# A change to a kernel

A Trainium2 kernel in raw Bass. Each change is traced through the code before it is run; then its result is given, and at the end why.

## The inputs

From the reference program:

~~~python
kernel_name = 'mk_gnn_resnorm_d2_gnn_r8_a479c0'
~~~

The reference program's inputs, by name, type and shape:

~~~text
x: float32 [1024, 768]
src: int32 [16384]
dst: int32 [16384]
L0_gnn_W1: float32 [768, 6144]
L0_gnn_a_src1: float32 [8, 768]
L0_gnn_a_dst1: float32 [8, 768]
L0_gnn_b1: float32 [6144]
L0_gnn_W2: float32 [6144, 768]
L0_gnn_a_src2: float32 [1, 768]
L0_gnn_a_dst2: float32 [1, 768]
L0_gnn_b2: float32 [768]
L1_gnn_W1: float32 [768, 768]
L1_gnn_b1: float32 [768]
L1_gnn_W2: float32 [768, 768]
L1_gnn_b2: float32 [768]
~~~

## The kernel

This version passes the check below. Parts that the changes do not touch are left out, as marked.

~~~python
import concourse.bass as bass
from concourse import mybir
from contextlib import ExitStack
F32 = mybir.dt.float32
F32R = mybir.dt.float32r
BF16 = mybir.dt.bfloat16
F16 = mybir.dt.float16
I16 = mybir.dt.int16
I32 = mybir.dt.int32
ALU = mybir.AluOpType
ACT = mybir.ActivationFunctionType
AX = mybir.AxisListType
P = 128
N = 1024
NB = N // P
D = 768
FB = D // P
HC = D // 2
H = 8
E = 16384
ET = E // P
HALF = N // 2
# ... lines 23 to 32 left out
def split_products(nc, out, stationary, moving, first, last, grouped=True):
# ... lines 34 to 37 left out
def gnn_resnorm(nc, x, src, dst, gat_w1, gat_a_src1, gat_a_dst1, gat_b1, gat_w2, gat_a_src2, gat_a_dst2, gat_b2,
                gcn_w1, gcn_b1, gcn_w2, gcn_b2, out):
    ctx = ExitStack()
    def sem(name):
        return nc.alloc_semaphore(name=name)
    with ctx:
# ... lines 44 to 53 left out
        ident = sb("ident", [P, P], F32)
# ... lines 55 to 65 left out
        psum = ctx.enter_context(nc.psum_tensor("psum", [P, 8 * 512], F32))
        banks = [psum[:, 512 * i:512 * (i + 1)] for i in range(8)]
# ... lines 68 to 75 left out
        def put(name, offset, shape, dt):
            size = 2 if dt in (BF16, F16, I16) else 4
            for n in shape[1:]:
                size *= n
            assert FREE + offset + size <= SBUF_TO, name
            return nc.alloc_sbuf_tensor_at(name, shape, dt, offset=FREE + offset)
# ... lines 82 to 89 left out
WD = 64
NW = N // WD
TG = 8
FIRM = 8
SLOTS = FIRM + 2
EP = ET // 2
U = 2 * H
def graph_and_layers(nc, sem, put, psum, banks, t):
    countT, ident, ones, ones_r = t["countT"], t["ident"], t["ones"], t["ones_r"]
# ... lines 99 to 104 left out
    xTh = put("xTh", 0, [P, FB, N], F32R)
    xTl = put("xTl", 24576, [P, FB, N], F32R)
# ... lines 107 to 114 left out
    a_bc = [put(f"a_bc{i}", 157696 + 4096 * i, [P, 2, CW], F32) for i in range(2)]
    staged = [put(f"staged{i}", 165888 + 2048 * i, [P, NB, P], BF16) for i in range(2)]
# ... lines 117 to 130 stand in the diff
    pair_i = put("pair_i", early + 11264, [NW, P], I32)
    win_i = put("win_i", early + 11776, [P, NW], I32)
# ... lines 133 to 140 stand in the diff
    win_f = put("win_f", late + 3200, [P, NW], F32)
    lane = put("lane", late + 3264, [P, NB * WD], F16)
    zero_b = put("zero_b", late + 4288, [P, 512], BF16)
    span = put("span", late + 5312, [P, 2], F32)
    range_f = put("range_f", late + 5344, [NW, 4], F32)
    range_i = put("range_i", late + 5376, [NW, 2], I32)
# ... lines 147 to 203 left out
    edges_in, rows_ready, const_g, const_v, const_c = (sem(n) for n in ("edges_in", "rows_ready", "const_g", "const_v", "const_c"))
    x_in = [sem(f"x_in{i}") for i in range(2)]
    key_int, key_made, keyT_full, low_out, key_out = (sem(n) for n in ("key_int", "key_made", "keyT_full", "low_out", "key_out"))
    span_done, touch_full, range_done = sem("span_done"), sem("touch_full"), sem("range_done")
# ... lines 208 to 214 stand in the diff
    staged_done, staged_turned, deg_sum, mask_done = sem("staged_done"), sem("staged_turned"), sem("deg_sum"), sem("mask_done")
    mask_out = [sem(f"mask_out{i}") for i in range(2)]
# ... lines 217 to 223 left out
    logit_sum, logitT_full, logitT_done, logits_out = (sem(n) for n in ("logit_sum", "logitT_full", "logitT_done", "logits_out"))
# ... lines 225 to 243 left out
    conv_sync, conv_gpsimd, conv_scalar, conv_vector, conv_tensor = graph_convolution(
        nc, put, banks, t, list(hot_ready + hot_free), agg_full, x1_normed, x1_out, sx_hi, sx_lo, bank_free, c_hi, c_loops)
# ... lines 246 to 257 left out
              [(NB - 2, 0), (NB - 1, 0), (NB - 2, 1), (NB - 1, 1)]
    def logits2_by(b, k):
# ... lines 260 to 272 stand in the diff
        if q % 3 == 1:
            return [(2 * (q // 3), 1, 0, CW // 2), (2 * (q // 3) + 1, 0, CW // 2, CW)]
# ... lines 275 to 281 left out
    def saved_steps(engine, g):
        q = ((g + 1) * P - 1) // CW
# ... lines 284 to 292 stand in the diff
            def load_weights(q):
                sp.dma_start(wr[q % 2][:, :, :], gat_w1[:, q * CW:(q + 1) * CW].rearrange("(f p) c -> p f c", p=P)).then_inc(w_in[q % 2], 16)
            def load_vectors(q):
                for k, name in enumerate(("gat_a_src1", "gat_a_dst1")):
# ... lines 297 to 300 left out
            def load_row(v):
                h = v % H
                sp.dma_start(row_bc[:, :], logits_d[h * NB:(h + 1) * NB, :].rearrange("b p -> (b p)").partition_broadcast(P)).then_inc(row_in, 16)
            def save_exponents(v):
                sp.wait_ge(expo_step, 4 * v + 4)
                if v >= 1:
                    sp.wait_ge(expo_in, 16 * v)
                sp.dma_start(expo_d.rearrange("k p -> p k"), expo[:, :, :].rearrange("p k c -> p (k c)"), allow_slow_non_contiguous=True).then_inc(expo_saved, 16)
            def spread_exponents(v):
                sp.wait_ge(expo_saved, 16 * (v + 1))
                if v >= 1:
                    sp.wait_ge(e_done, NB * v)
                sp.dma_start(expo_bc[:, :, :].rearrange("p k n -> p (k n)"), expo_d.rearrange("k p -> (k p)").partition_broadcast(P)).then_inc(expo_in, 16)
            def save_logits(m):
                sp.wait_ge(logitT_done, m + 1)
                sp.dma_start(logits_d[2 * NB * m:2 * NB * (m + 1), :], logitT[:, :]).then_inc(logits_out, 16)
# ... lines 317 to 321 left out
            def load_second(g):
                if g >= 3:
                    sp.wait_ge(w2_lo, g - 2)
                h, k = (g // FB) % H, g % FB
# ... lines 326 to 341 stand in the diff
                    n = q * NB + b
# ... lines 343 to 345 left out
                    if q < QN - 2 and b == 0:
# ... lines 347 to 350 left out
                        load_weights(q + 2)
# ... lines 352 to 358 left out
                    if n == STEPS - 1:
                        spread_exponents(1)
# ... lines 361 to 363 left out
                    if (q, b - 1) in MASK_AT:
# ... lines 365 to 388 stand in the diff
                load_second(g)
            for u in range(U):
                w = u + 2
                if u == U - 1:
# ... lines 393 to 398 left out
                    for i, name in enumerate(("gat_a_src2", "gat_a_dst2")):
                        sp.dma_start(a2_bc[:, i, :], t[name].rearrange("a c -> (a c)").partition_broadcast(P)).then_inc(a2_in, 16)
                for k in range(FB):
# ... lines 402 to 427 left out
                    if k == (0 if u % H else 2) and w < U:
                        save_exponents(w)
                        if w + 1 < U:
                            if u == 0:
                                save_logits(3)
                                sp.wait_ge(logits_out, 64)
# ... lines 434 to 457 left out
        def _(pool):
            nc.gpsimd.iota(lane_i[:, :], pattern=[[1, NB * WD]], base=0, channel_multiplier=0).then_inc(const_g, 1)
            nc.gpsimd.iota(pair_i[:, :], pattern=[[1, EP], [0, 2]], base=0, channel_multiplier=0).then_inc(const_g, 1)
            nc.gpsimd.iota(win_i[:, :], pattern=[[WD, NW]], base=0, channel_multiplier=0).then_inc(const_g, 1)
            nc.gpsimd.memset(ident[:, :], 0.0).then_inc(const_g, 1)
            pool.wait_ge(const_g, 4)
# ... lines 464 to 475 stand in the diff
                i = (q + 1) % 2
                for f in range(FB):
                    pool.wait_ge(w_hi, FB * (q + 1) + f + 1)
                    nc.gpsimd.tensor_tensor(wl[i][:, f, :], wr[i][:, f, :], wh[i][:, f, :].bitcast(F32), ALU.subtract).then_inc(w_lo, 1)
# ... lines 480 to 489 left out
        def _(act):
            def weights_high(q, f):
                act.wait_ge(w_in[q % 2], 16 * (q // 2 + 1))
                nc.scalar.copy(wh[q % 2][:, f, :], wr[q % 2][:, f, :]).then_inc(w_hi, 1)
# ... lines 494 to 524 stand in the diff
                    act.wait_ge(h_saved[n % 4], 16 * (n // 4))
                nc.scalar.copy(st[n % 4][:, :, 0, :], banks[n % 6][:, :].rearrange("p (g c) -> p g c", g=4)).then_inc(main_hi, 1)
# ... lines 527 to 534 left out
            def weight_high(v, i):
# ... lines 536 to 538 left out
                elif i == 0 and v >= 2:
                    act.wait_ge(a_full, (v - 1) * FB)
                nc.scalar.copy(ph[v % 2][:, i, :], pf[:, i % 2, :]).then_inc(p_hi, 1)
            for q in range(QN):
                for b in range(NB):
# ... lines 544 to 547 left out
                        exponentials(0, b)
# ... lines 549 to 554 stand in the diff
                        weights_high(q + 1, b - 1)
                    if (q, b) in MASK_AT:
                        m = MASK_AT[(q, b)]
                        act.wait_ge(staged_turned, m + 1)
                        act.wait_ge(const_c, 3)
                        if m >= HNB + 2:
                            act.wait_ge(mask_out[m % 2], 16 * (m // 2))
# ... lines 562 to 571 stand in the diff
            def second_high(g):
# ... lines 573 to 575 left out
                elif g >= 3:
                    act.wait_ge(c_used, g - 2)
                nc.scalar.copy(w2h[:, g % 3, :], w2r[:, g % 3, :]).then_inc(w2_hi, 1)
# ... lines 579 to 590 left out
            def leave_direct(c):
                nc.scalar.copy(rows[c // 2][:, c % 2, 0:CW], direct(c)[:, :]).then_inc(rows_out, 1)
# ... lines 593 to 597 left out
            def leave_rest(i):
                act.wait_ge(rows_turned, 1)
                nc.scalar.copy(rows[i][:, :, CW:D], banks[1 + 3 * i][:, :].rearrange("p (c f) -> p c f", c=2)).then_inc(rows_out, 1)
# ... lines 601 to 722 left out
            for half in range(2):
                for i in range(NB + 1):
                    if i < NB:
                        if half == 1 and i == 0:
                            for k in range(2):
                                act.wait_ge(expo2_full, 3 + k)
                                nc.scalar.copy(expo_row[:, k, :], banks[7 - k][:, :]).then_inc(row_out, 1)
# ... lines 730 to 735 left out
                    if i >= 1:
# ... lines 737 to 739 left out
                        nc.scalar.copy(p2h[half][:, i - 1, :], pfb[:, (i - 1) % 2, :]).then_inc(p_hi, 1)
# ... lines 741 to 749 left out
        def _(dve):
            nc.vector.memset(zero_b[:, :], 0.0).then_inc(hot_free[0], SLOTS)
            nc.vector.memset(ones[:, :], 1.0).then_inc(const_c, 1)
            dve.wait_ge(const_c, 1)
            nc.vector.tensor_copy(ones_r[:, :], ones[:, :]).then_inc(hot_free[1], SLOTS)
            nc.vector.memset(unlinked[:, :], -NOT_LINKED).then_inc(const_c, 1)
            nc.vector.memset(minus_one[:, :], -1.0).then_inc(const_c, 1)
            dve.wait_ge(const_g, 3)
            nc.vector.tensor_copy(lane[:, :], lane_i[:, :]).then_inc(const_v, 1)
            nc.vector.tensor_copy(upto[:, :], pair_i[:, :]).then_inc(const_v, 1)
            nc.vector.tensor_copy(win_f[:, :], win_i[:, :]).then_inc(const_v, 1)
            dve.wait_ge(const_v, 3)
# ... lines 762 to 769 stand in the diff
            nc.vector.tensor_scalar(parts_i[:, 0, 1, :], edge_i[:, 0, :], 7, 6, ALU.logical_shift_right, ALU.logical_shift_left).then_inc(key_int, 1)
            nc.vector.tensor_scalar(parts_i[:, 1, 0, :], edge_i[:, 1, :], WD - 1, None, ALU.bitwise_and).then_inc(key_int, 1)
            dve.wait_ge(key_int, 1)
            nc.vector.tensor_copy(key_f[:, 1, :], parts_i[:, 1, 1, :]).then_inc(key_made, 1)
# ... lines 774 to 776 left out
            nc.vector.tensor_tensor(key_f[:, 0, :], parts_i[:, 0, 0, :], parts_i[:, 1, 0, :], ALU.add).then_inc(key_made, 1)
# ... lines 778 to 780 left out
            nc.vector.tensor_scalar(touch[:, 0, :], win_f[:, :], span[:, 0:1], float(-WD), ALU.subtract, ALU.is_gt).then_inc(span_done, 1)
            nc.vector.tensor_scalar(touch[:, 1, :], win_f[:, :], span[:, 1:2], None, ALU.is_le).then_inc(span_done, 1)
            dve.wait_ge(span_done, 4)
            nc.vector.tensor_tensor(touch[:, 0, :], touch[:, 0, :], touch[:, 1, :], ALU.mult).then_inc(span_done, 1)
            dve.wait_ge(keyT_full, 2)
            nc.vector.tensor_copy(keyT[:, 0:P], banks[6][:, 0:P]).then_inc(low_out, 1)
            dve.wait_ge(touch_full, 1)
            dve.wait_ge(const_v, 5)
            nc.vector.tensor_tensor(touchT[:, 0, :], banks[7][0:NW, 0:P], upto_end[0:NW, :], ALU.mult).then_inc(range_done, 1)
            nc.vector.tensor_tensor(touchT[:, 1, :], banks[7][0:NW, 0:P], upto[0:NW, :], ALU.mult).then_inc(range_done, 1)
# ... lines 791 to 794 left out
            nc.vector.tensor_scalar(range_f[:, 0:1], range_f[:, 0:1], FIRM / 2 + 1.0, -1.0, ALU.max, ALU.mult).then_inc(range_done, 1)
            dve.wait_ge(range_done, 5)
            nc.vector.tensor_scalar(range_f[:, 2:3], range_f[:, 0:1], float(EP), None, ALU.add).then_inc(range_done, 1)
            dve.wait_ge(range_done, 6)
            nc.vector.tensor_scalar(range_f[:, 3:4], range_f[:, 1:2], range_f[:, 2:3], FIRM / 2 + 1.0, ALU.subtract, ALU.max).then_inc(range_done, 1)
            dve.wait_ge(range_done, 7)
# ... lines 801 to 834 stand in the diff
                    dve.wait_ge(a_in[q % 2], 32 * (q // 2 + 1))
                dve.wait_ge(main_hi, n + 1)
                s = parts_before[n]
                for h, part, lo, hi in segments(q):
                    for k in range(2):
                        if s >= 2:
                            dve.wait_ge(part_sum, s - 1)
                        nc.vector.tensor_tensor_reduce(out=junk[:, s % 2, 0:hi - lo], in0=banks[n % 6][:, lo:hi], in1=a_bc[q % 2][:, k, lo:hi], scale=1.0,
                                                       scalar=0.0, op0=ALU.mult, op1=ALU.add,
                                                       accum_out=logit_parts[:, b, h, k, part:part + 1]).then_inc(part_sum, 1)
                        s += 1
            def logits_of(m):
                dve.wait_ge(part_sum, parts_before[3 * (m + 1) * NB])
                hs = slice(2 * m, 2 * m + 2)
# ... lines 849 to 852 left out
                nc.vector.tensor_scalar(src_logit02[:, hs, :], src_logit[:, hs, :], SLOPE, None, ALU.mult).then_inc(logit_sum, 1)
            def logits_turned(m, bank):
                dve.wait_ge(logitT_full, m + 1)
                if m >= 1:
                    dve.wait_ge(logits_out, 16 * m)
                nc.vector.tensor_copy(logitT[:, :], bank[0:2 * NB, 0:P]).then_inc(logitT_done, 1)
# ... lines 859 to 881 left out
            def weights(v, i):
# ... lines 883 to 890 left out
                nc.vector.scalar_tensor_tensor(out=pf[:, i % 2, :], in0=e1[:, i % 2, :], scalar=1.0,
                                               in1=countT[:, i, half * HALF:(half + 1) * HALF], op0=ALU.min, op1=ALU.mult).then_inc(p_full, 1)
            def weight_low(v, i):
                dve.wait_ge(p_hi, v * NB + i + 1)
                nc.vector.tensor_tensor(pl[v % 2][:, i, :], pf[:, i % 2, :], ph[v % 2][:, i, :].bitcast(F32), ALU.subtract).then_inc(p_lo, 1)
# ... lines 896 to 906 left out
            def sum_low(v):
                dve.wait_ge(sum_hi, v + 1)
                nc.vector.tensor_tensor(psum_l[:, :], psum_rows[:, :], psum_h[:, :].bitcast(F32), ALU.subtract).then_inc(sum_lo, 1)
            def second_low(g):
                dve.wait_ge(w2_hi, g + 1)
                nc.vector.tensor_tensor(w2l[:, g % 3, :], w2r[:, g % 3, :], w2h[:, g % 3, :].bitcast(F32), ALU.subtract).then_inc(w2_lo, 1)
            def inverse(v, bank):
# ... lines 914 to 916 left out
                nc.vector.reciprocal(rden[:, :], bank[:, :]).then_inc(rden_done, 1)
            for q in range(QN):
                for b in range(NB):
                    n = q * NB + b
                    logit_parts_of(q, b)
                    nc.vector.tensor_tensor(st[n % 4][:, :, 1, :], banks[n % 6][:, :].rearrange("p (g c) -> p g c", g=4),
# ... lines 923 to 944 stand in the diff
                        v = EXPONENTS_AT.index((q, b))
# ... lines 946 to 961 left out
            def average(g):
# ... lines 963 to 967 left out
                nc.vector.tensor_tensor(mean[:, g % 2, :], banks[6 + g % 2][:, :], rden[:, :], ALU.mult).then_inc(a_out, 1)
# ... lines 969 to 972 left out
            def head_low(g):
                dve.wait_ge(h_hi, g + 1)
                nc.vector.scalar_tensor_tensor(out=hl[:, g % 3, :], in0=he[:, g % 2, :], scalar=1.0, in1=hh[:, g % 3, :].bitcast(F32),
                                               op0=ALU.subtract, op1=ALU.subtract).then_inc(h_lo, 1)
# ... lines 977 to 1260 left out
            for c in range(HNB):
                loops_high(nc, ch, countT, ident, 0, c).then_inc(c_loops, 1)
# ... lines 1263 to 1272 left out
        def _(pe):
            pe.wait_ge(const_g, 5)
            for i in (1, 0):
                pe.wait_ge(key_made, 2 - i)
                nc.tensor.transpose(banks[6 - i][:, 0:P], key_f[:, i, :], ident[:, :]).then_inc(keyT_full, 1)
            pe.wait_ge(span_done, 5)
            nc.tensor.transpose(banks[7][0:NW, 0:P], touch[:, 0, :], ident[:, :]).then_inc(touch_full, 1)
            pe.wait_ge(rows_ready, 64)
            K = H * FB
            nc.tensor.transpose(banks[4][:, 0:K], rows_in[:, :], ident[0:K, 0:K])
            for i in range(3):
                last = nc.tensor.transpose(banks[4][:, 256 + i * FB:256 + (i + 1) * FB], small_in[:, i, :], ident[0:FB, 0:FB])
            last.then_inc(cols_full, 1)
            def turn_x(g):
# ... lines 1287 to 1343 stand in the diff
                    pe.wait_ge(w_lo, FB * q)
# ... lines 1345 to 1351 stand in the diff
                    if n == 0:
                        for part in (xTh, xTl):
                            for f in range(FB):
                                nc.tensor.matmul(banks[0][:, :], part[:, f, bs], wh[0][:, f, :], start=(part is xTh and f == 0), stop=False)
                        for f in range(FB):
                            pe.wait_ge(w0_lo, f + 1)
                            last = nc.tensor.matmul(banks[0][:, :], xTh[:, f, bs], wl[0][:, f, :], start=False, stop=(f == FB - 1))
                    for f in range(FB) if n else ():
# ... lines 1360 to 1365 stand in the diff
                        if m >= 1:
                            pe.wait_ge(mask_done, 2 * m)
                        for s in range(NB):
# ... lines 1369 to 1389 stand in the diff
                g = u * FB + k
                pe.wait_ge(hc_in[g % 3], 16 * (g // 3 + 1))
                if g == 0:
                    pe.wait_ge(logitT_done, 3)
                elif g == 1:
                    pe.wait_ge(dinvT_done, 1)
                elif k == 0:
# ... lines 1397 to 1406 left out
            def project_turned(u, k):
# ... lines 1408 to 1410 left out
                first, final = u % H == 0 and k == 0, u % H == H - 1 and k == FB - 1
                if first and u:
                    pe.wait_ge(rows_out, 10)
                for j in range(2):
                    fs = slice(CW + j * P, CW + (j + 1) * P)
                    last = split_products(nc, banks[1 + 3 * j][:, :], (w2h[:, g % 3, fs], w2l[:, g % 3, fs]), (hh[:, g % 3, :], hl[:, g % 3, :]),
                                          first, final, grouped=False)
                if final:
                    last.then_inc(turn_full, 1)
            def project_direct(u, k, blocks):
                g = u * FB + k
                first, final = u % H == 0 and k == 0, u % H == H - 1 and k == FB - 1
                for c in blocks:
                    bs = slice(c * P, (c + 1) * P)
                    last = split_products(nc, direct(c)[:, :], (hh[:, g % 3, bs], hl[:, g % 3, bs]), (w2h[:, g % 3, 0:CW], w2l[:, g % 3, 0:CW]),
                                          first, final, grouped=False)
# ... lines 1427 to 1574 left out
def graph_convolution(nc, put, banks, t, spare, x1_agg, x1_normed, x1_out, sx_hi, sx_lo, bank_free, ch_hi, ch_loops):
    countT, ident, dinv, gcn_bias1 = t["countT"], t["ident"], t["dinv"], t["gcn_bias1"]
# ... lines 1577 to 1648 left out
    def gpsimd(pool):
# ... lines 1650 to 1652 left out
        for i in range(NB):
            count = rows[:, i % HNB, 0:HALF]
# ... lines 1655 to 1679 left out
        for half in range(2):
# ... lines 1681 to 1725 left out
        for half in range(2):
# ... lines 1727 to 1806 left out
    def tensor(pe, many):
        pe.wait_ge(ch_hi, NB)
        pe.wait_ge(ch_loops, HNB)
        for group in ((0, 1, 2, 3), (4, 5)):
# ... lines 1811 to 1826 left out
            for f in group:
                nc.tensor.matmul(banks[f][:, :], xl[:, NB - 1, f * P:(f + 1) * P], ch[:, NB - 1, :], start=False, stop=True,
                                 skip_group_check=True).then_inc(y_full, 1)
        for half in range(2):
# ... lines 1831 to 1833 left out
            for f in range(FB) if half else ():
                bank = banks[f % 2]
# ... lines 1836 to 1931 left out
~~~

## The check

Each version is built for the chip and then run in the instruction-level simulator with its race detector on. The run must end, and the outputs must be finite and agree with the reference within bounds. A version can fail by a data race, a semaphore race, a deadlock, NaN or inf, wrong values, a read of memory that it has not written, or a refusal by the build. The simulator fills memory that was never written with NaN and refuses most reads of bytes that still belong to an earlier tile. The race detector takes semaphore waits and drains, with what follows from them, as order. Queue order serves between TensorE's matmuls and transposes, except in the row-tile case below; on another engine it does not order a compute instruction's write after an earlier compute instruction's read, whatever the distance. It also counts as data races, when nothing orders them, two engines on one PSUM bank and 32-partition quadrant, reads included; two matmuls from different row tiles of one tiling mode into one bank and quadrant; and two Pool instructions in which different Q7 cores both read or both write the same 16 partitions, the cores being counted from each operand's start partition. A wait on an engine's compute instruction covers its earlier compute instructions. Most reads of SBUF or PSUM bytes last written under another tensor's name are refused, padding included.

## Change 1, to the kernel above

~~~diff
--- before.py
+++ after.py
@@ -117,14 +117,14 @@
     lane_sums = put("lane_sums", 169984, [P, N], F32)
     ident_b = put("ident_b", 179200, [P, P], BF16)
     mask_late = put("mask_late", 174080, [P, 2, N], BF16)
-    hot_low = put("hot_low", 86016, [P, 2 * ET * P], BF16)
-    xr = put("xr", 118784, [P, NB, D], F32)
-    hot_key = [put("hot_key0", 143360, [P, SLOTS, NB * WD], BF16), put("hot_key1", 165888, [P, SLOTS, NB * WD], BF16)]
+    hot_key = [put("hot_key0", 86016, [P, SLOTS, NB * WD], BF16), put("hot_key1", 165888, [P, SLOTS, NB * WD], BF16)]
+    hot_low = [put("hot_low0", 96256, [P, P, SLOTS], BF16), put("hot_low1", 176128, [P, P, SLOTS], BF16)]
+    xr = put("xr", 102400, [P, NB, D], F32)
     early = 24576
     edge_i = put("edge_i", early, [P, 2, P], I32)
     parts_i = put("parts_i", early + 1024, [P, 2, 2, P], I32)
     lanes = put("lanes", 180224, [P, P, TG], I16)
-    key16 = put("key16", 182272, [P, P], I16)
+    key16 = put("key16", 182272, [P, 2 * P], I16)
     rows_in = put("rows_in", early + 7168, [H * FB, P], F32)
     small_in = put("small_in", early + 7680, [FB, 3, P], F32)
     lane_i = put("lane_i", early + 9216, [P, NB * WD], I32)
@@ -133,8 +133,7 @@
     touchT = put("touchT", early + 12288, [NW, 2, P], F32)
     late = 184320
     key_f = put("key_f", late, [P, 2, P], F32)
-    neg_ident = put("neg_ident", 177152, [P, P], F32R)
-    keyT = put("keyT", late + 5408, [P, 2 * P], F32)
+    keyT = put("keyT", 182784, [P, 2 * P], F32)
     upto = put("upto", late + 2048, [NW, P], F32)
     upto_end = put("upto_end", late + 2560, [NW, P], F32)
     touch = put("touch", late + 3072, [P, 2, NW], F32)
@@ -208,7 +207,6 @@
     low_hot, lanes_made = sem("low_hot"), sem("lanes_made")
     hot_ready = [sem(f"hot_ready{w}") for w in range(NW)]
     hot_free = [sem(f"hot_free{w}") for w in range(NW)]
-    x_less = sem("x_less")
     count_full, count_out = sem("count_full"), sem("count_out")
     cols_full, cols_done = sem("cols_full"), sem("cols_done")
     x_turned, x_hi, x_lo = sem("x_turned"), sem("x_hi"), sem("x_lo")
@@ -260,13 +258,19 @@
         return LOGITS2.index((b, k)) + 1
     STEPS = QN * NB
     XG = 2 * FB
-    XA = 4
-    BLOCK_AT = {(b // 2, 1 + 4 * (b % 2)): b for b in range(NB)}
-    MASK_AT = {(b // 2, 3 + 4 * (b % 2)): b for b in range(NB)}
-    LOGITS_AT = {3 * m + 4: m for m in range(3)}
-    SUMS_AT = [(1, 2), (1, 6), (2, 2), (2, 6)]
+    X_AFTER = {0: range(FB, FB + 4), 1: range(FB + 4, XG)}
+    HOT_A = {2 * w + 1: w for w in range(NW)}
+    HOT_B = {2 * w + 2: w for w in range(NW)}
+    COUNT_AFTER = {2 * w + 4: w for w in range(NW)}
+    QM = 5
+    BLOCK_AT = {(QM + b // 2, 1 + 4 * (b % 2)): b for b in range(NB)}
+    MASK_AT = {(QM + b // 2, 3 + 4 * (b % 2)): b for b in range(NB)}
+    TURN_AT = {(4, 4): 0, (9, 2): 1, (10, 4): 2}
+    TURNED_AT = {(4, 5): 0, (9, 3): 1, (10, 6): 2}
+    SAVE_AT = {(4, 7): 0, (9, 5): 1, (11, 0): 2}
+    SUMS_AT = [(5, 2), (5, 6), (6, 2), (6, 6)]
     DEG_PARTS = len(SUMS_AT)
-    EXPONENTS_AT = [(5, 4), (6, 4), (9, 4)]
+    EXPONENTS_AT = [(7, 1), (8, 1), (10, 5)]
     def segments(q):
         if q % 3 == 0:
             return [(2 * (q // 3), 0, 0, CW)]
@@ -284,9 +288,9 @@
         for i in range(4):
             engine.wait_ge(h_saved[i], 16 * (2 * q + 2))
     def x_bank(g):
-        return banks[g % 4]
-    def count_bank(j):
-        return banks[4 + j % 4]
+        return banks[g if g < FB else (6, 7, 4, 5, 6, 7)[g - FB]]
+    def count_bank(w):
+        return banks[6 + w % 2]
     with nc.Block() as block:
         @block.sync
         def _(sp):
@@ -326,16 +330,12 @@
                 sp.dma_start(w2r[:, g % 3, :], gat_w2[h * D + k * P:h * D + (k + 1) * P, :]).then_inc(w2_in[g % 3], 16)
             sp.dma_start(edge_i[:, 0, :], t["src"].rearrange("(t p) -> t p", p=P)).then_inc(edges_in, 16)
             sp.dma_start(edge_i[:, 1, :], t["dst"].rearrange("(t p) -> t p", p=P)).then_inc(edges_in, 16)
-            sp.dma_start(rows_in[:, :], t["gat_b1"].rearrange("(k p) -> k p", p=P)).then_inc(rows_ready, 16)
-            for i, name in enumerate(("gat_a_src2", "gat_a_dst2")):
-                sp.dma_start(small_in[:, i, :], t[name].rearrange("a (k p) -> (a k) p", p=P)).then_inc(rows_ready, 16)
-            sp.dma_start(small_in[:, 2, :], t["gcn_b1"].rearrange("(k p) -> k p", p=P)).then_inc(rows_ready, 16)
             for i in range(2):
                 sp.dma_start(xr[:, i * HNB:(i + 1) * HNB, :], x[i * HALF:(i + 1) * HALF, :].rearrange("(b p) f -> p b f", p=P)).then_inc(x_in[i], 16)
-            load_weights(0)
+                if i == 0:
+                    load_weights(0)
             load_vectors(0)
             load_vectors(1)
-            sp.wait_ge(x_turned, XG)
             load_weights(1)
             for q in range(QN):
                 for b in range(NB):
@@ -365,24 +365,25 @@
                         save_mask(MASK_AT[(q, b - 1)])
                     if b == 0 and (q - 1, NB - 1) in MASK_AT:
                         save_mask(MASK_AT[(q - 1, NB - 1)])
-                    if q in LOGITS_AT and b == 5:
-                        save_logits(LOGITS_AT[q])
-                    if (q, b) == (5, 0):
+                    if (q, b) in SAVE_AT:
+                        save_logits(SAVE_AT[(q, b)])
+                    if (q, b) == (5, 1):
+                        sp.wait_ge(count_out, NW)
                         sp.wait_ge(logits_out, 16)
                         load_row(0)
-                    if (q, b) == (5, 3):
+                    if (q, b) == (7, 4):
+                        save_exponents(0)
+                        load_row(1)
+                    if (q, b) == (7, 7):
+                        spread_exponents(0)
+                    if (q, b) == (8, 4):
+                        save_exponents(1)
+                    if (q, b) == (10, 0):
+                        sp.wait_ge(logits_out, 32)
+                        load_row(2)
+                    if (q, b) == (10, 4):
                         sp.wait_ge(dinvT_done, 1)
                         sp.dma_start(dinv_d, dinvT[:, :]).then_inc(dinv_out, 16)
-                    if (q, b) == (5, 6):
-                        save_exponents(0)
-                        load_row(1)
-                    if (q, b) == (6, 3):
-                        spread_exponents(0)
-                    if (q, b) == (6, 6):
-                        save_exponents(1)
-                    if (q, b) == (8, 0):
-                        sp.wait_ge(logits_out, 32)
-                        load_row(2)
             for i in range(4):
                 sp.wait_ge(h_saved[i], 16 * STEPS // 4)
             for g in range(3):
@@ -464,12 +465,13 @@
             nc.gpsimd.affine_select(out=ident[:, :], in_=ident[:, :], compare_op=ALU.not_equal, fill=1.0, base=0,
                                     pattern=[[-1, P]], channel_multiplier=1).then_inc(const_g, 1)
             nc.gpsimd.iota(lanes[:, :, :], pattern=[[1, P], [0, TG]], base=0, channel_multiplier=0).then_inc(lanes_made, 1)
-            pool.wait_ge(count_out, NW)
-            for done in hot_ready + hot_free:
-                pool.sem_clear(done)
             for q in range(QN - 1):
-                for b in (2 * q, 2 * q + 1):
-                    if b < NB:
+                if q == QM:
+                    pool.wait_ge(count_out, NW)
+                    for done in hot_ready + hot_free:
+                        pool.sem_clear(done)
+                for b in (2 * (q - QM), 2 * (q - QM) + 1):
+                    if 0 <= b < NB:
                         if b >= 2:
                             pool.wait_ge(staged_turned, b - 1)
                         nc.gpsimd.tensor_copy(staged[b % 2][:, :, :], countT[:, :, b * P:(b + 1) * P]).then_inc(staged_done, 1)
@@ -494,31 +496,26 @@
             def x_high(g):
                 act.wait_ge(x_turned, g + 1)
                 nc.scalar.copy(xTh[:, g % FB, (g // FB) * HALF:(g // FB + 1) * HALF], x_bank(g)[:, :]).then_inc(x_hi, 1)
-            def x_low(g):
-                act.wait_ge(x_less, g + 1)
-                nc.scalar.copy(xTl[:, g % FB, (g // FB) * HALF:(g // FB + 1) * HALF], x_bank(g)[:, :]).then_inc(x_lo, 1)
+            nc.scalar.dma_start(rows_in[:, :], t["gat_b1"].rearrange("(k p) -> k p", p=P)).then_inc(rows_ready, 16)
+            for i, name in enumerate(("gat_a_src2", "gat_a_dst2")):
+                nc.scalar.dma_start(small_in[:, i, :], t[name].rearrange("a (k p) -> (a k) p", p=P)).then_inc(rows_ready, 16)
+            nc.scalar.dma_start(small_in[:, 2, :], t["gcn_b1"].rearrange("(k p) -> k p", p=P)).then_inc(rows_ready, 16)
             act.wait_ge(keyT_full, 1)
-            nc.scalar.copy(key16[:, :], banks[5][:, 0:P]).then_inc(key_out, 1)
+            nc.scalar.copy(key16[:, 0:P], banks[5][:, 0:P]).then_inc(key_out, 1)
             act.wait_ge(cols_full, 1)
             nc.scalar.copy(ident_b[:, :], ident[:, :]).then_inc(cols_done, 1)
             nc.scalar.copy(bias1[:, :], banks[4][:, 0:H * FB]).then_inc(cols_done, 1)
             nc.scalar.copy(a2_cols[:, :, :], banks[4][:, 256:256 + 2 * FB].rearrange("p (k c) -> p c k", k=2)).then_inc(cols_done, 1)
             nc.scalar.copy(gcn_bias1[:, :], banks[4][:, 256 + 2 * FB:256 + 3 * FB]).then_inc(cols_done, 1)
-            for half in range(2):
-                for g in range(half * XA, half * XA + XA):
-                    x_high(g)
-                act.wait_ge(range_done, 9)
-                for g in range(half * XA, half * XA + XA):
-                    x_low(g)
-            for w in range(NW):
+            for g in range(FB):
+                if g == 0:
+                    act.wait_ge(key_made, 2)
+                x_high(g)
+            for f in range(FB):
+                weights_high(0, f)
+            def count_leaves(w):
                 act.wait_ge(count_full, w + 1)
                 nc.scalar.copy(countT[:, :, w * WD:(w + 1) * WD], count_bank(w)[:, :].rearrange("p (s d) -> p s d", s=NB)).then_inc(count_out, 1)
-                if w < XA:
-                    x_high(2 * XA + w)
-                if 1 <= w <= XA:
-                    x_low(2 * XA + w - 1)
-                if w in range(2, 2 + FB):
-                    weights_high(0, w - 2)
             def main_high(n):
                 act.wait_ge(main_full, n + 1)
                 if n >= 4:
@@ -549,6 +546,11 @@
                     main_high(q * NB + b)
                     if q == QN - 1 and b >= 1:
                         weight_high(0, b - 1)
+                    if q == 0 and b in X_AFTER:
+                        for g in X_AFTER[b]:
+                            x_high(g)
+                    if q * NB + b in COUNT_AFTER:
+                        count_leaves(COUNT_AFTER[q * NB + b])
                     if q + 1 < QN and 1 <= b <= FB:
                         if b == 1 and q >= 1:
                             act.wait_ge(main_full, q * NB)
@@ -562,10 +564,10 @@
                         for i in range(2):
                             nc.scalar.activation(mask_of(m)[:, i * 512:(i + 1) * 512], banks[6 + i][:, :], ACT.Relu, bias=unlinked[:, 0:1],
                                                  scale=NOT_LINKED).then_inc(mask_done, 1)
-                    if (q, b) == (4, 6):
+                    if (q, b) == (9, 6):
                         act.wait_ge(deg_step, 3)
                         nc.scalar.activation(deg[:, :], deg[:, :], ACT.Sqrt).then_inc(root_done, 1)
-                    if (q, b) == (5, 2):
+                    if (q, b) == (10, 2):
                         act.wait_ge(dinvT_full, 1)
                         nc.scalar.copy(dinvT[:, :], banks[7][0:NB, 0:P]).then_inc(dinvT_done, 1)
             weight_high(0, NB - 1)
@@ -762,8 +764,6 @@
             nc.vector.tensor_scalar(upto_end[:, :], upto[:, :], -1.0, float(EP), ALU.mult, ALU.add).then_inc(const_v, 1)
             dve.wait_ge(const_v, 4)
             nc.vector.tensor_scalar(upto[:, :], upto[:, :], 1.0, None, ALU.add).then_inc(const_v, 1)
-            dve.wait_ge(const_g, 5)
-            nc.vector.tensor_scalar(neg_ident[:, :], ident[:, :], -1.0, None, ALU.mult).then_inc(const_c, 1)
             dve.wait_ge(edges_in, 32)
             nc.vector.tensor_scalar(parts_i[:, 1, 1, :], edge_i[:, 0, :], P - 1, None, ALU.bitwise_and).then_inc(key_int, 1)
             nc.vector.tensor_scalar(parts_i[:, 0, 0, :], edge_i[:, 1, :], 6, 9, ALU.logical_shift_right, ALU.logical_shift_left).then_inc(key_int, 1)
@@ -801,34 +801,39 @@
             nc.vector.tensor_scalar(range_f[:, 2:3], range_f[:, 2:3], 2.0, None, ALU.mult).then_inc(range_done, 1)
             dve.wait_ge(range_done, 8)
             nc.vector.tensor_copy(range_i[:, :], range_f[:, 2:4]).then_inc(range_done, 1)
-            dve.wait_ge(key_out, 1)
-            dve.wait_ge(lanes_made, 1)
-            for j in range(ET // TG):
-                nc.vector.tensor_tensor(hot_low[:, 0:P * ET].rearrange("p (l t) -> p l t", t=ET)[:, :, j * TG:(j + 1) * TG], lanes[:, :, :],
-                                        key16[:, j * TG:(j + 1) * TG].unsqueeze(1).to_broadcast([P, P, TG]), ALU.is_equal).then_inc(low_hot, 1)
-            dve.wait_ge(range_done, 9)
-            dve.wait_ge(low_out, 1)
-            first = dve.value_load(range_i[0:1, 0:1], min_val=0, max_val=ET - SLOTS)
-            pairs = dve.value_load(range_i[0:1, 1:2], min_val=FIRM // 2 + 1, max_val=EP)
-            for w in range(NW):
+            def x_low(g):
+                dve.wait_ge(x_hi, g + 1)
+                ns = slice((g // FB) * HALF, (g // FB + 1) * HALF)
+                nc.vector.tensor_tensor(xTl[:, g % FB, ns], x_bank(g)[:, :], xTh[:, g % FB, ns].bitcast(F32), ALU.subtract).then_inc(x_lo, 1)
+            def hot_some(w, first, js):
+                for j in js:
+                    nc.vector.tensor_scalar(hot_key[w % 2][:, j, :], lane[:, :], keyT[:, bass.ds(first + j, 1)], float(-NB * WD * w),
+                                            ALU.subtract, ALU.is_equal).then_inc(hot_ready[w], 1)
+            def hot_begin(w, first):
                 if w >= 2:
                     dve.wait_ge(count_full, w - 1)
-                for j in range(FIRM):
-                    nc.vector.tensor_scalar(hot_key[w % 2][:, j, :], lane[:, :], keyT[:, bass.ds(first + j, 1)], float(-NB * WD * w),
-                                            ALU.subtract, ALU.is_equal).then_inc(hot_ready[w], 1)
-                    if j == 4 and w + 1 < NW:
-                        next_first = dve.value_load(range_i[w + 1:w + 2, 0:1], min_val=0, max_val=ET - SLOTS)
-                if w + 1 < NW:
-                    next_pairs = dve.value_load(range_i[w + 1:w + 2, 1:2], min_val=FIRM // 2 + 1, max_val=EP)
+                nc.vector.tensor_tensor(hot_low[w % 2][:, :, 0:FIRM], lanes[:, :, :],
+                                        key16[:, bass.ds(first, FIRM)].unsqueeze(1).to_broadcast([P, P, FIRM]), ALU.is_equal).then_inc(hot_ready[w], 1)
+                hot_some(w, first, range(FIRM // 2))
+            def hot_end(w, first):
+                hot_some(w, first, range(FIRM // 2, FIRM))
+                pairs = dve.value_load(range_i[w:w + 1, 1:2], min_val=FIRM // 2 + 1, max_val=EP)
                 with dve.Fori(FIRM // 2, pairs) as q:
+                    dve.wait_ge(hot_free[w], q * 2 + 2)
+                    nc.vector.tensor_tensor(hot_low[w % 2][:, :, FIRM:SLOTS], lanes[:, :, 0:2],
+                                            key16[:, bass.ds(q * 2 + first, 2)].unsqueeze(1).to_broadcast([P, P, 2]), ALU.is_equal).then_inc(hot_ready[w], 1)
                     for j in range(2):
-                        dve.wait_ge(hot_free[w], q * 2 + (j + 1))
                         nc.vector.tensor_scalar(hot_key[w % 2][:, FIRM + j, :], lane[:, :], keyT[:, bass.ds(q * 2 + first + j, 1)], float(-NB * WD * w),
                                                 ALU.subtract, ALU.is_equal).then_inc(hot_ready[w], 1)
-                first, pairs = next_first, next_pairs
+            for g in range(FB):
+                x_low(g)
             for f in range(FB):
                 dve.wait_ge(w_hi, f + 1)
                 nc.vector.tensor_tensor(wl[0][:, f, :], wr[0][:, f, :], wh[0][:, f, :].bitcast(F32), ALU.subtract).then_inc(w0_lo, 1)
+            dve.wait_ge(range_done, 9)
+            dve.wait_ge(low_out, 1)
+            dve.wait_ge(key_out, 1)
+            dve.wait_ge(lanes_made, 1)
             def logit_parts_of(q, b):
                 n = q * NB + b
                 if b == 0:
@@ -923,22 +928,32 @@
                                             st[n % 4][:, :, 0, :].bitcast(F32), ALU.subtract).then_inc(main_lo, 1)
                     if q % 3 == 2 and b == NB - 1 and q < QN - 1:
                         logits_of(q // 3)
-                    if q in LOGITS_AT and b == 3:
-                        logits_turned(LOGITS_AT[q], banks[6])
+                    if q == 0 and b in X_AFTER:
+                        for g in X_AFTER[b]:
+                            x_low(g)
+                    if n in HOT_B:
+                        hot_end(HOT_B[n], first)
+                    if n in HOT_A:
+                        w = HOT_A[n]
+                        first = dve.value_load(range_i[w:w + 1, 0:1], min_val=0, max_val=ET - SLOTS)
+                        hot_begin(w, first)
+                    if (q, b) in TURNED_AT:
+                        logits_turned(TURNED_AT[(q, b)], banks[6])
                     if (q, b) in SUMS_AT:
+                        dve.wait_ge(count_out, NW)
                         ts = slice(SUMS_AT.index((q, b)) * N // DEG_PARTS, (SUMS_AT.index((q, b)) + 1) * N // DEG_PARTS)
                         nc.vector.tensor_reduce(lane_sums[:, ts], countT[:, :, ts].rearrange("p s n -> p n s"), AX.X, ALU.add).then_inc(deg_sum, 1)
-                    if (q, b) == (4, 5):
+                    if (q, b) == (9, 5):
                         dve.wait_ge(deg_sum, DEG_PARTS + 1)
                         nc.vector.tensor_scalar(deg[:, :], banks[7][:, 0:NB], 1.0, None, ALU.add).then_inc(deg_step, 1)
                         dve.wait_ge(deg_step, 1)
                         nc.vector.tensor_scalar(many[:, 0:NB], deg[:, :], EXACT_COUNT, None, ALU.is_gt).then_inc(deg_step, 1)
                         dve.wait_ge(deg_step, 2)
                         nc.vector.tensor_reduce(many[:, NB:NB + 1], many[:, 0:NB], AX.X, ALU.add).then_inc(deg_step, 1)
-                    if (q, b) == (4, 7):
+                    if (q, b) == (9, 7):
                         dve.wait_ge(root_done, 1)
                         nc.vector.reciprocal(dinv[:, :], deg[:, :]).then_inc(dinv_done, 1)
-                    if (q, b) == (5, 2):
+                    if (q, b) == (10, 2):
                         dve.wait_ge(many_full, 1)
                         nc.vector.tensor_copy(many_i[0:1, 0:1], banks[6][0:1, 0:1]).then_inc(many_done, 1)
                     if (q, b) in EXPONENTS_AT:
@@ -1287,57 +1302,38 @@
                 f, half = g % FB, g // FB
                 if f == 0:
                     pe.wait_ge(x_in[half], 16)
-                if g >= 4:
+                if g == 4:
+                    pe.wait_ge(cols_done, 4)
+                if g == 5:
+                    pe.wait_ge(key_out, 1)
+                if g == FB:
+                    pe.wait_ge(low_out, 1)
+                    pe.wait_ge(range_done, 2)
+                if g >= FB + 4:
                     pe.wait_ge(x_lo, g - 3)
                 for j in range(4):
                     last = nc.tensor.matmul(x_bank(g)[:, j * P:(j + 1) * P], xr[:, 4 * half + j, f * P:(f + 1) * P], ident[:, :],
-                                            start=(j == 0), stop=False, is_transpose=True, skip_group_check=True)
+                                            start=(j == 0), stop=(j == 3), is_transpose=True, skip_group_check=True)
                 last.then_inc(x_turned, 1)
-            def lessen_x(g):
-                f, half = g % FB, g // FB
-                pe.wait_ge(x_hi, g + 1)
-                nc.tensor.matmul(x_bank(g)[:, :], neg_ident[:, :], xTh[:, f, half * HALF:(half + 1) * HALF],
-                                 start=False, stop=True, skip_group_check=True).then_inc(x_less, 1)
-            pe.wait_ge(low_out, 1)
-            pe.wait_ge(key_out, 1)
-            pe.wait_ge(const_c, 4)
-            for half in range(2):
-                for g in range(half * XA, half * XA + XA):
-                    turn_x(g)
-                if half == 0:
-                    pe.wait_ge(range_done, 9)
-                    first = pe.value_load(range_i[0:1, 0:1], min_val=0, max_val=ET - SLOTS)
-                    pairs = pe.value_load(range_i[0:1, 1:2], min_val=FIRM // 2 + 1, max_val=EP)
-                for g in range(half * XA, half * XA + XA):
-                    lessen_x(g)
-            pe.wait_ge(cols_done, 4)
-            pe.wait_ge(low_hot, ET // TG)
-            for w in range(NW):
+            def count(w, pairs):
                 bank = count_bank(w)
-                if w >= 4:
-                    pe.wait_ge(count_out, w - 3)
+                if w >= 2:
+                    pe.wait_ge(count_out, w - 1)
                 for j in range(FIRM):
-                    pe.wait_ge(hot_ready[w], j + 1)
-                    mm = nc.tensor.matmul(bank[:, :], hot_low[:, bass.ds(first + j, P, ET)], hot_key[w % 2][:, j, :],
+                    pe.wait_ge(hot_ready[w], j + 2)
+                    mm = nc.tensor.matmul(bank[:, :], hot_low[w % 2][:, :, j], hot_key[w % 2][:, j, :],
                                           start=(j == 0), stop=False, skip_group_check=True)
                     if j == 0 and 2 <= w + 1 < NW:
                         mm.then_inc(hot_free[w + 1], SLOTS)
-                    if j == 4 and w + 1 < NW:
-                        next_first = pe.value_load(range_i[w + 1:w + 2, 0:1], min_val=0, max_val=ET - SLOTS)
-                if w + 1 < NW:
-                    next_pairs = pe.value_load(range_i[w + 1:w + 2, 1:2], min_val=FIRM // 2 + 1, max_val=EP)
                 with pe.Fori(FIRM // 2, pairs) as q:
                     for j in range(2):
-                        pe.wait_ge(hot_ready[w], q * 2 + (j + 1))
-                        nc.tensor.matmul(bank[:, :], hot_low[:, bass.ds(q * 2 + first + j, P, ET)], hot_key[w % 2][:, FIRM + j, :],
+                        pe.wait_ge(hot_ready[w], q * 3 + (j - 1))
+                        nc.tensor.matmul(bank[:, :], hot_low[w % 2][:, :, FIRM + j], hot_key[w % 2][:, FIRM + j, :],
                                          start=False, stop=False, skip_group_check=True).then_inc(hot_free[w], 1)
-                first, pairs = next_first, next_pairs
                 nc.tensor.matmul(bank[:, 0:P], zero_b[:, 0:P], zero_b[:, 0:P], start=False, stop=True, skip_group_check=True).then_inc(count_full, 1)
-                if w < XA:
-                    turn_x(2 * XA + w)
-                if 1 <= w <= XA:
-                    lessen_x(2 * XA + w - 1)
-            pe.wait_ge(x_lo, XG)
+            for g in range(FB):
+                turn_x(g)
+            pe.wait_ge(x_lo, FB)
             pe.wait_ge(w_hi, FB)
             for q in range(QN):
                 if q >= 1:
@@ -1345,7 +1341,7 @@
                 for b in range(NB):
                     n = q * NB + b
                     if n == 4:
-                        pe.wait_ge(count_out, NW)
+                        pe.wait_ge(x_lo, XG)
                     if n >= 6:
                         pe.wait_ge(main_lo, n - 5)
                     bs = slice(b * P, (b + 1) * P)
@@ -1360,6 +1356,14 @@
                         last = split_products(nc, banks[n % 6][:, :], (xTh[:, f, bs], xTl[:, f, bs]), (wh[q % 2][:, f, :], wl[q % 2][:, f, :]),
                                               f == 0, f == FB - 1)
                     last.then_inc(main_full, 1)
+                    if n in X_AFTER:
+                        for g in X_AFTER[n]:
+                            turn_x(g)
+                    if n + 1 in COUNT_AFTER:
+                        w = COUNT_AFTER[n + 1]
+                        pairs = pe.value_load(range_i[w:w + 1, 1:2], min_val=FIRM // 2 + 1, max_val=EP)
+                    if n in COUNT_AFTER:
+                        count(COUNT_AFTER[n], pairs)
                     if (q, b) in BLOCK_AT:
                         m = BLOCK_AT[(q, b)]
                         pe.wait_ge(staged_done, m + 1)
@@ -1369,21 +1373,23 @@
                             last = nc.tensor.matmul(banks[6 + s // 4][:, (s % 4) * P:(s % 4 + 1) * P], staged[m % 2][:, s, :], ident_b[:, :],
                                                     start=True, stop=True)
                         last.then_inc(staged_turned, 1)
-                    if (q, b) == (4, 0):
+                    if (q, b) == (9, 0):
                         pe.wait_ge(mask_done, 2 * NB)
                         pe.wait_ge(deg_sum, DEG_PARTS)
                         for i in range(NB):
                             last = nc.tensor.matmul(banks[7][:, i:i + 1], lane_sums[:, i * P:(i + 1) * P], ones[:, 0:1], start=True, stop=True)
                         last.then_inc(deg_sum, 1)
-                    if q in LOGITS_AT and b == 1:
-                        m = LOGITS_AT[q]
+                    if (q, b) in TURN_AT:
+                        m = TURN_AT[(q, b)]
                         pe.wait_ge(logit_sum, 3 * m + 3)
-                        if m == 1:
+                        if m == 0:
+                            pe.wait_ge(count_out, NW)
+                        elif m == 2:
                             pe.wait_ge(many_done, 1)
                         nc.tensor.transpose(banks[6][0:2 * NB, 0:P], src_logit[:, 2 * m:2 * m + 2, :].rearrange("p h b -> p (h b)"), ident[:, :]).then_inc(logitT_full, 1)
-                    if (q, b) == (5, 1):
+                    if (q, b) == (10, 1):
                         pe.wait_ge(dinv_done, 1)
-                        pe.wait_ge(logitT_done, 1)
+                        pe.wait_ge(logitT_done, 2)
                         nc.tensor.transpose(banks[7][0:NB, 0:P], dinv[:, :], ident[:, :]).then_inc(dinvT_full, 1)
                         nc.tensor.matmul(banks[6][0:1, 0:1], many[:, NB:NB + 1], ones[:, 0:1], start=True, stop=True).then_inc(many_full, 1)
             def gather(u, k):
~~~

### Trace

1. Hunks in order.
- Allocations: `hot_low` becomes two [P, P, SLOTS] buffers. `hot_key0`, `xr` and `keyT` move, `key16` doubles and `neg_ident` goes.
- `x_less` goes.
- Schedule tables: counting windows move between main steps n=4..34. Blocks and masks move to q=5..8. The logit turns move to (4,4), (9,2), (10,4).
- `x_bank` uses banks 0-5, then 6,7,4,5,6,7. `count_bank` uses banks 6 and 7.
- SP: the small loads move away, the `x_turned` wait before `load_weights(1)` is dropped, and saves and row loads are rescheduled.
- Pool: the `count_out` wait and `sem_clear` move to q=5.
- ACT: takes the small DMAs, `x_high` for g<6, and `count_leaves`.
- DVE: `x_low` by subtraction, `hot_begin`/`hot_end`, and new places for the logit copies and sums.
- PE: `turn_x` with stop, `count`, and the new turn and block points.

2. Space. `hot_key0` is 86016..96256, `hot_low0` 96256..98816, `xr` 102400..126976. `hot_key1` is 165888..176128, `hot_low1` 176128..178688, before `ident_b` at 179200. `lanes` ends at 182272, `key16` at 182784, `keyT` at 183808, below `late` = 184320. These are disjoint. The places of `wr`, `wh`, `wl` and `st` are left out, so overlap with them cannot be decided here.

3. Does `x_low` overwrite early tensors still being read? g=0 writes 24576..26624, over `edge_i` and part of `parts_i`. ACT waits `key_made` 2 before `x_high(0)`, DVE waits `x_hi`, and DVE has waited `span_done` 4, so those reads are complete. No fault there.

4. PSUM during the x turns. g=4 waits `cols_done` 4 for bank 4, and g=5 waits `key_out` for bank 5. g=6 and 7 wait `low_out` and `range_done` 2 for banks 6 and 7. g=8 and 9 reuse banks 4 and 5 after `pe.wait_ge(x_lo, FB)`. g=10 waits `x_lo` 7 and g=11 waits 8, which cover g=6 and g=7. Main step 4 waits `x_lo` 12, and DVE issues those after step 1 without needing step 4.

5. Does PE read `range_i` too early, now that its `range_done` 9 wait is gone? The first `value_load` is after n=3. PE has waited `x_lo` 6 by then, and DVE writes `range_i` before its `x_low` instructions; a wait on a DVE instruction covers its earlier ones. Ordered.

6. Hot semaphores. `hot_begin` adds 1 for low and 4 keys, giving 5; `hot_end` adds 4, giving 9. PE waits j+2: 2 at j=0, 9 at j=7. The loop starts at q=4: low makes 10, keys 11 and 12, and PE waits `q * 3 + (j - 1)` = 11, 12. At q=5 both sides give 14 and 15. `hot_free` starts at 10; DVE waits 10 at q=4 and 12 at q=5, after PE's two increments. At the last trip, q=63, first is 0 and the key columns end at 127; in general first + 2*pairs ≤ 128. The counts match.

7. Can the interleaving deadlock? DVE may sit in `hot_end(w)` at n=2w+2 until PE runs `count(w)` at n=2w+4. PE needs `main_lo` 2w-1 there, while DVE has given 2w+3. For w=2, PE at n=8 needs the q=1 weights: ACT makes the last at n=6, after `count_leaves(1)`, which needs `count(1)` at PE step 6. DVE has passed `hot_end(1)` by then. `count(w)` waits `count_out` w-1, made at ACT step 2w. The last, w=15, is at n=34. No cycle shows.

8. Buffer reuse and clears. `hot_begin(w)` waits `count_full` w-1, so window w-2 has been read. Pool clears after `count_out` 16; that follows `count_full` 16, which follows every PE wait and the last `hot_ready` increment, itself after DVE's last `hot_free` wait. The clear is ordered.

9. Bank 6 around the first logit turn. At (4,4), n=36, PE waits `count_out` 16 and transposes into `banks[6][0:2 * NB, 0:P]`. DVE reads it in `logits_turned(0, banks[6])` at (4,5), n=37, incrementing `logitT_done`. The next bank 6 writer is `BLOCK_AT` (5,1), n=41, m=0: matmuls for s=0..3 into `banks[6 + s // 4]`. Does a wait order that after DVE's read?

10. The printed waits of that block are `pe.wait_ge(staged_done, m + 1)` = 1, and `mask_done` only when m>=1. `staged_done` 1 comes from Pool at q=5, after `count_out` 16 and Pool's q=4 work. That work needs `w_hi` 30, made by ACT at n=38. ACT's `h_saved[2]` wait of 144 there covers the save of n=34, so at most DVE's work of step 34. None of these reaches DVE's copy at n=37.

11. Does the main stream close it? Step 41 waits `main_lo` n-5 = 36, the increment of step 35. Even `main_lo` 38 (step 37) precedes the copy in DVE's program; only 39 would cover it, and PE asks for that at n=44. The weight wait at q=5, `w_lo` 30, is the Pool/ACT chain of step 10. SP waits `logitT_done` 1 in `save_logits(0)` at (4,7), but its later stores feed ACT from n=44 onward.

12. The other turns have a guard. After (9,2), the bank 6 use at (10,1) waits `logitT_done` 2. The turn at (10,4) waits `many_done`. Before the change the first turn came after all blocks, and `pe.wait_ge(logitT_done, 1)` guarded the next use of bank 6. The new order puts block 0 between and gives it no such wait.

13. The two accesses are PE writing all partitions of bank 6 and DVE reading partitions 0..15 of bank 6, in the shared quadrant 0. The Trainium skill's PSUM page says two engines on one bank and 32-partition quadrant collide and that software must semaphore-guard by bank × quadrant. Queue order within PE says nothing about DVE's progress.

14. Weighing: the window counts, clears and range loads close. The unordered pair of steps 9-11 exists on every schedule as a missing order, whichever engine happens to be faster. Placement against left-out buffers stays undecided. The forecast is a data race on PSUM bank 6 between DVE's first logit copy and PE's first block transpose.

Verdict before the run: it fails with a data race (chance of passing: 8 in 100).

### Result

The version failed with a data race.

~~~text
PsumBankConflict: PSUM bank conflict (core 0): PE WRITE(psum) and the earlier DVE READ(psum) both use PSUM bank 6, partitions 0-31, and nothing orders them: the earlier instruction is DVE instruction #495 and engine PE is only synchronized with DVE instructions through #476.
Prior Instruction I-6470 : DVE TensorCopy wait:S[logitT_full]>=1 out=[dt.float32@logitT_116_set:[[128, 16], [1, 128]]] in=[dt.float32@psum_set+3072:[[4096, 16], [1, 128]]]  update:S[logitT_done]++1
Current Instruction I-11823 :  PE Matmult wait:S[staged_done]>=1 out=[dt.float32@psum_set+3072:[[4096, 128], [1, 128]]] in=[dt.bfloat16@ident_b_87_set:[[128, 128], [1, 128]], dt.bfloat16@staged0_84_set:[[1024, 128], [1, 128]]] start_tensor_calc=True stop_tensor_calc=True tile_size=(128, 128) tile_position=(0, 0) 
~~~

## Trying a fix

Steps 9 to 11 found it: DVE #495 (I-6470) is the `logits_turned` copy at (4,5), and I-11823 is block 0's matmul at (5,1). PE is synchronized with DVE only through #476. Block 0 needs a wait on `logitT_done` 1 before it writes bank 6.

~~~diff
--- before.py
+++ after.py
@@ -1370,4 +1370,6 @@
                         if m >= 1:
                             pe.wait_ge(mask_done, 2 * m)
+                        else:
+                            pe.wait_ge(logitT_done, 1)
                         for s in range(NB):
                             last = nc.tensor.matmul(banks[6 + s // 4][:, (s % 4) * P:(s % 4 + 1) * P], staged[m % 2][:, s, :], ident_b[:, :],
~~~

Block 0 now follows the first copy out of bank 6. That copy, at n=37, needs only main step 37 and the transpose from n=36, so PE's wait at n=41 closes no cycle. Later turns are guarded by `mask_done`, `logitT_done` 2 and `many_done`. The run had already passed the counting windows. The risk is a later fault in the rescheduled masks or exponents, or in placement against left-out buffers. Chance of passing: 77 in 100.

The patched version passed the check.

The run confirms that the wait on `logitT_done` 1 orders the first logit copy before block 0, and that no other fault remains in the check. The patched version was not run on a chip. The patch cures the fault, and the new windows and turns keep their places. It gives up only PE running block 0 ahead of that copy. The later bank 6 turns printed have their guards, so no other place needs mending.

## Why change 1 failed

The deciding rule is that two engines on one PSUM bank and quadrant need an order, reads included. It stands in the check's text and in the Trainium skill's PSUM page.

Before the change the last block came at q=3 and the first turn at (4,1), behind `pe.wait_ge(mask_done, 2 * NB)`, so block 0 never followed a logit copy.

A chip is exposed too, though not run. That page gives `PSUM_COLLISION` and mostly wrong data for a colliding reader.

The trace in hindsight. The forecast was right. Steps 9 to 11 decided it. One number in step 10 is false: "needs `w_hi` 30". Pool at q=4 waits `FB * (q + 1) + f + 1`, 31 to 36, so 36 is needed. The place given, ACT at n=38, is right for 36, and the `h_saved[2]` wait of 144 recounts, so the conclusion stands. Step 6's bound for general `first` rests partly on left-out lines, and so does step 11's "from n=44 onward", since the place of the store within an SP step is not printed. Step 2's open doubt about left-out buffers was not settled by the failing run. The patched version passed with the placements unchanged, which supports them in the simulator.

To carry over. When a schedule change moves a PSUM bank's user ahead of another, look at the first trip of the next user, whose guard may be skipped by `if m >= 1`, and find an order, by a wait on it or through other engines, after every earlier access by another engine to the same bank and quadrant. A main-stream increment issued just before such an access does not cover it.
